# A change to a kernel

A Trainium2 kernel in raw Bass. Each change is traced through the code before it is run; then its result is given, and at the end why.

## The inputs

The reference program's inputs, by name, type and shape:

~~~text
L0_attn_x: float32 [1, 1024, 512]
L0_attn_wq_a: float32 [128, 512]
L0_attn_q_a_ln_w: float32 [128]
L0_attn_wq_b: float32 [4096, 128]
L0_attn_wkv_a: float32 [96, 512]
L0_attn_kv_a_ln_w: float32 [32]
L0_attn_wkv_b: float32 [6144, 32]
L0_attn_wo: float32 [512, 4096]
L0_ffn_gate_w: int32 [1376, 512]
L0_ffn_gate_s: float32 [1]
L0_ffn_up_w: int32 [1376, 512]
L0_ffn_up_s: float32 [1]
L0_ffn_down_w: int32 [512, 1376]
L0_ffn_down_s: float32 [1]
L0_c: float32 [1, 512]
L0_wmod: float32 [512, 3072]
~~~

## The kernel

This version passes the check below. Parts that the changes do not touch are left out, as marked.

~~~python
import concourse.bass as bass
from concourse import mybir
from concourse.alu_op_type import AluOpType as ALU
from contextlib import ExitStack
import math
import numpy as np
F32 = mybir.dt.float32
F32R = mybir.dt.float32r
BF16 = mybir.dt.bfloat16
I32 = mybir.dt.int32
ACT = mybir.ActivationFunctionType
AX = mybir.AxisListType
P = 128
S, D, H = 1024, 512, 32
R, L, HALF = 128, 32, 32
NOPE, VD = 64, 128
I = 1376
G, HG = 8, 4
KR = 2 * HALF + L
KD = D // P
NS = S // P
QB = 512
NQB = S // QB
NC, IT = I // P, I % P
NCH = NC + 1
EPS_RMS, EPS_LN = 1e-6, 1e-5
FLOOR = 0.25
MASKED = -1e30
STEPS = [(qb, kt) for qb in range(NQB) for kt in range((qb + 1) * QB // P)]
NSTEP = len(STEPS)
ADDS = [s for s in range(NSTEP) if STEPS[s][1] > 0]
NADD = len(ADDS)
ROWS = R + KR + 2 * HALF
KV = R + 2 * HALF
COLUMN_PARTS, ROW_PARTS = [1, 0, 4, 3], [2, 5]
def maxima_parts():
    parts = []
    for qt in range(NS):
        for lo in range(0, (qt + 1) * P, 512):
            w = min(512, (qt + 1) * P - lo)
            n = 512 // w
            parts += [(qt, lo, w, h, n) for h in range(0, HG, n)]
    return sorted(parts, key=lambda part: (part[0] >= NS // 2, part[3] + part[4]))
PARTS = maxima_parts()
HANDED = (1,)
def softmax_scale():
    m = 0.1 * math.log(128.0) + 1.0
    return (NOPE + 2 * HALF) ** -0.5 * m * m
def width(s):
    qb, kt = STEPS[s]
    return min(QB, (qb + 1) * QB - kt * P)
def units_of(s):
    return width(s) // P
def first_tile(s):
    return (STEPS[s][0] + 1) * QB // P - units_of(s)
EXPS = [(s, i, min(2, units_of(s) - i)) for s in range(NSTEP) for i in range(0, units_of(s), 2)]
NEXP = len(EXPS)
FIRST_EXP = [min(e for e in range(NEXP) if EXPS[e][0] == s) for s in range(NSTEP)]
LAST_EXP = [max(e for e in range(NEXP) if EXPS[e][0] == s) for s in range(NSTEP)]
DIAGONALS = [s for s in range(NSTEP) if first_tile(s) == STEPS[s][1]]
UNITS = [(s, i) for s in range(NSTEP) for i in range(units_of(s))]
NUNIT = len(UNITS)
VALUE_LAG, ADD_LAG = 3, 2
HELD = [s for s in range(NSTEP - 1) if units_of(s) == 2]
def due(n, lag, held=()):
    after = [s + 1 if s in held else s for s in range(NSTEP)]
    return [((n - lag) // NUNIT * -1, s) for s in range(NSTEP)
            if UNITS.index((after[s], units_of(after[s]) - 1)) == (n - lag) % NUNIT]
VALUES = [due(n, VALUE_LAG, HELD) for n in range(NUNIT)]
SUMS = [due(n, ADD_LAG) for n in range(NUNIT)]
LATE_VALUES = [s for n in range(NUNIT) for ago, s in VALUES[n] if ago]
LATE_SUMS = [s for n in range(NUNIT) for ago, s in SUMS[n] if ago]
def blocks_of(qb):
    return (qb + 1) * QB // P
# ... lines 75 to 84 left out
        self.lnq, self.bias = sem("lnq_scaled"), sem("projection_bias")
# ... lines 86 to 89 left out
        self.pj, self.ss, self.rt, self.inv = sem("projected"), sem("squares"), sem("rms_roots"), sem("rms_inverse")
        self.cr, self.kr, self.t2 = sem("latents_read"), sem("key_made"), sem("latents_turned")
        self.qh, self.ql = sem("latents_high"), sem("latents_low")
        self.wf, self.wh, self.wl = sem("w_folded"), sem("w_high"), sem("w_low")
        self.side, self.free = sem("side_filled"), [sem(f"side_bank{b}_free") for b in range(3)]
# ... lines 95 to 122 left out
        self.lnq = take("lnq", [P, 1])
# ... lines 124 to 153 left out
        self.inverse = take("inverse", [P, QB // L])
        self.RT = take("RT", [P, 4, 512])
        self.RE = take("RE", [P, 2, 512])
        self.WP = take("WP", [P, 2 * P])
# ... lines 158 to 160 left out
        self.WF = take("WF", [P, 3 * P])
# ... lines 162 to 181 left out
        self.key = take("key", [P, 2, KR])
# ... lines 183 to 231 left out
    def take(self, name, shape, dt=F32):
        size = 2 if dt == BF16 else 4
        for n in shape[1:]:
            size *= n
        offset = self.at
        self.at += (size + 31) // 32 * 32
        assert self.at <= 229344, name
        return self.nc.alloc_sbuf_tensor_at(name, shape, dt, offset=offset)
    def hidden_part(self, hl, b):
        whole = self.Q[:, b, hl].rearrange("p f h q -> p (f h q)")
        lo = whole.shape[1] // 2 if b == 0 else 0
        return whole[:, lo:lo + NCH * P].rearrange("p (c n) -> p c n", n=P)
    def key_parts(self, b):
        return self.key[:, b].rearrange("p (n c) -> p c n", c=3)
    def slot(self, s):
        qb, kt = STEPS[s]
        return self.SUM[qb] if kt == 0 else self.PR[:, ADDS.index(s) % 2]
    def out_of(self, g, qb):
        return self.attn[:, g, qb * QB:(qb + 1) * QB]
QUERY_PLACES = [(0.10, ("w", 0), 0.5), (0.105, ("w", 1), 0.15), (0.11, ("w", 2), 0.15), (0.26, ("even", 0), 1.2),
                (0.29, ("odd", 0), 1.2), (0.34, ("lat", 0), 1.3), (0.38, ("split", 0), 0.0),
                (0.47, ("even", 1), 1.2), (0.50, ("odd", 1), 1.2), (0.55, ("lat", 1), 1.3), (0.60, ("split", 1), 0.0)]
WINDOW_US = 57.0
SLACK = 0.04
def maxima_places(begin, end):
    cost = [0.14 + w * n / 960 for _, _, w, _, n in PARTS]
    places = [(begin + (end - begin) * sum(cost[:k]) / sum(cost), ("part", k), cost[k]) for k in range(len(PARTS))]
    return places + [(end + 0.02, ("join",), 0.1), (end + 0.07, ("rows",), 0.3)]
def group_places(g, places):
    return [(place, (name[0], g) + name[1:], 0.0 if name[0] in ("even", "odd") and g in HANDED else busy)
            for place, name, busy in places]
def window_table(w):
    places = []
    if w == G - 1:
        places += group_places(w, [(0.06 + 0.1 * m, ("fold", m), 1.3) for m in range(G)])
        places += group_places(w, [(0.3 + 0.3 * n, ("gate", n), 2.5) for n in range(2)])
        places += group_places(w, [(0.38 + 0.06 * (KD * n + d), ("mod", 2 + n, d), 0.6) for n in range(2) for d in range(KD)])
    else:
        places += group_places(w + 1, maxima_places(0.04, 0.78))
        if w < G - 2:
            places += group_places(w + 2, QUERY_PLACES)
    if w > 0:
        places += [(0.15, ("den", w - 1, 1), 0.7), (0.16, ("inv", w - 1, 1), 0.8), (0.24, ("norm", w - 1, 1), 0.0)]
    places += [(0.42, ("den", w, 0), 0.7), (0.43, ("inv", w, 0), 0.8), (0.50, ("norm", w, 0), 0.0)]
    places.sort(key=lambda x: x[0])
    table = []
    free = 0.0
    for n in range(NUNIT):
        place = (n + 1) / NUNIT
        for ago, s in SUMS[n]:
            if s in ADDS:
                free = max(free, place) + (HG * width(s) / 960 + 0.07) / WINDOW_US
        names = []
        while places and (n == NUNIT - 1 or max(places[0][0], free - SLACK) <= place):
            _, name, busy = places.pop(0)
            names.append(name)
            free = max(free, place) + busy / WINDOW_US
        table.append(names)
    return table
TABLES = [window_table(w) for w in range(G)]
FIRST_FOLDS = [("w", 0, i) for i in range(3)]
FIRST_QUERIES = [[(kind, 0, hf) for kind in ("even", "odd", "lat", "split")] for hf in range(2)]
INPUT_STEPS = {2: FIRST_FOLDS, NS - 3: FIRST_QUERIES[0][0:2], NS - 2: FIRST_QUERIES[0][2:4], NS - 1: [("modrow", 0, 0)]}
FIRST_MAXIMA = [("modrow", 0, 1)]
FIRST_MAXIMA += [key for _, key, _ in sorted(group_places(0, maxima_places(0.04, 0.84)) + group_places(1, QUERY_PLACES),
                                             key=lambda x: x[0])]
BANKED = ("w", "even", "odd", "lat", "part", "rows", "den", "fold", "modrow")
def side_turns():
    order = sum(INPUT_STEPS.values(), []) + FIRST_QUERIES[1] + FIRST_MAXIMA
    for w in range(G):
        for names in TABLES[w]:
            order += names
    order.append(("den", G - 1, 1))
    return {key: n for n, key in enumerate(key for key in order if key[0] in BANKED)}
TURN = side_turns()
DEN0 = {w: TURN[("den", w, 0)] for w in range(G)}
DEN1 = {w: TURN[("den", w, 1)] for w in range(G)}
def bank_of(turn):
    return 5 + turn % 3
def freed(key):
    return TURN[key] // 3 + 1
def sp_program(nc, t, out, M, S_):
    sp = nc.sync
    def wait_free(engine, key):
        engine.wait_ge(S_.free[TURN[key] % 3], freed(key))
    def load_columns(n):
        sp.dma_start(M.mod_c[n], t["wmod_c"][n]).then_inc(S_.wm[n], 16)
    def load_rows(n):
        sp.wait_ge(S_.mc, n + 1)
        sp.dma_start(M.mod_r[n], t["wmod_r"][n]).then_inc(S_.wm[4 + n], 16)
    def load_weights(g):
        if g > 0:
            sp.wait_ge(S_.wl, g)
        sp.dma_start(M.WP[:], t["wq_pe"][g]).then_inc(S_.w, 16)
        sp.dma_start(M.WN[:].rearrange("p h r -> p (h r)"), t["wq_nope"][g]).then_inc(S_.w, 16)
        sp.dma_start(M.WK[:].rearrange("p h r -> p (h r)"), t["wk"][g]).then_inc(S_.w, 16)
    def send_queries(g, hf):
        cols = slice(hf * QB, hf * QB + QB)
        sp.wait_ge(S_.tl, 2 * g + hf + 1)
        if g > 1:
            sp.wait_ge(S_.sc, NEXP * (g - 2) + (FIRST_EXP[4] if hf == 0 else NEXP))
        for h in range(HG):
            sp.dma_start(M.Q[0:KR, g % 2, :, hf, h, :].bitcast(F32),
                         M.TQ[h * L:(h + 1) * L, :, :, cols].bitcast(F32)).then_inc(S_.q[hf][h], 16)
    def send_maxima(g):
        wait_free(sp, ("rows", g))
        sp.dma_start(M.Q[KR:KR + 1, g % 2, 0].rearrange("p f h (n q) -> p (f h n) q", q=P).bitcast(F32),
                     M.NM[:].bitcast(F32)).then_inc(S_.nd, 16)
    def load_wo(m):
        if m >= 2:
            sp.wait_ge(S_.side, TURN[("fold", G - 1, m - 2)] + 1)
        sp.dma_start(M.WO[m % 2], t["wo"][m].rearrange("p (h d) -> p h d", h=HG)).then_inc(S_.wo[m % 2], 16)
    def load_chunk(ch):
        b, m = ch % 2, P if ch < NC else IT
        for k, name in ((0, "gate_w"), (1, "up_w")):
            sp.dma_start(M.WI[:, b, k, :, 0:m], t[name][:, :, ch * P:ch * P + m]).then_inc(S_.fw[b], 16)
        sp.dma_start(M.DI[0:m, b, :], t["down_w"][ch * P:ch * P + m, :]).then_inc(S_.fw[b], 16)
# ... lines 349 to 406 left out
def pe_program(nc, M, PS, S_):
    pe = nc.tensor
    def mod_rows(n, dst):
        pe.wait_ge(S_.wm[4 + n], 16)
        pe.wait_ge(S_.scb, 1)
        for k in range(KD):
            ins = pe.matmul(dst, M.scb[:, k, :], M.mod_r[n][:, k, :], start=(k == 0), stop=(k == KD - 1))
        return ins
    def shift_projected():
        pe.wait_ge(S_.wa, 16)
        pe.wait_ge(S_.mc, 2)
        for k in range(KD):
            ins = pe.matmul(PS[0:1, 5, 0:ROWS], M.mod_col[:, 1, k:k + 1], M.WA[:, k, :], start=(k == 0), stop=(k == KD - 1))
        ins.then_inc(S_.m, 1)
    def turn_inputs(st):
        b = st % 2
        pe.wait_ge(S_.xn, st + 1)
        if st >= 2:
            pe.wait_ge(S_.lo, st - 1)
        for d in range(KD):
            ins = pe.transpose(PS[:, b, d * P:(d + 1) * P], M.x[:, st, d * P:(d + 1) * P], M.ident[:])
        ins.then_inc(S_.tr, 1)
    def project_inputs(st):
# ... lines 430 to 435 left out
        for n, (h, w) in enumerate(((M.hH[:, st], M.WAH), (M.hL[st], M.WAH), (M.hH[:, st], M.WAL))):
            if n == 2:
                pe.wait_ge(S_.wal, 1)
            for k in range(KD):
                pe.matmul(PS[:, 2 + b, 0:ROWS], h[:, k, :], w[:, k, :], start=(n == 0 and k == 0), stop=False)
        pe.wait_ge(S_.one, 2)
        pe.wait_ge(S_.bias, 2)
        for hl in range(2):
            ins = pe.matmul(PS[:, 2 + b, 0:ROWS], M.oner[:], M.bias[:, hl, :], start=False, stop=hl == 1)
        ins.then_inc(S_.pj, 1)
    def turn_latents(st):
        b = st % 2
        half = PS[:, 4, :]
        pe.wait_ge(S_.kr, st + 1)
        if st >= 1:
            pe.wait_ge(S_.ql, st)
        pe.transpose(half[:, 0:P], M.qn[:, b, :], M.ident[:])
        pe.transpose(half[0:KR, P:2 * P], M.key[:, b, :], M.ident[:]).then_inc(S_.t2, 1)
    def side_bank(turn):
        if turn >= 3:
            pe.wait_ge(S_.free[turn % 3], turn // 3)
        return PS[:, bank_of(turn), :]
    def fold_nope(g, i):
        bank = side_bank(TURN[("w", g, i)])
        pe.wait_ge(S_.w, 48 * (g + 1))
        for h in ((0, 1), (2,), (3,))[i]:
            ins = pe.matmul(bank[:, h * L:(h + 1) * L], M.WN[:, h, :], M.WK[:, h, :], start=True, stop=True)
        ins.then_inc(S_.side, 1)
    def project_queries(kind, g, hf):
        block = ("even", "odd", "lat").index(kind)
        cols = slice(hf * 512, hf * 512 + 512)
        bank = side_bank(TURN[(kind, g, hf)])
        pe.wait_ge(S_.wl, g + 1)
        if g == 0:
            pe.wait_ge(S_.ql, NS // 2 * (hf + 1))
        for k, (w, q) in enumerate(((M.WH, M.QNH), (M.WL, M.QNH), (M.WH, M.QNL))):
            ins = pe.matmul(bank, w[:, block * P:(block + 1) * P], q[:, cols], start=(k == 0), stop=(k == 2))
        ins.then_inc(S_.side, 1)
    def maxima_part(g, k):
        qt, lo, w, h0, n = PARTS[k]
        bank = side_bank(TURN[("part", g, k)])
        diagonal = (qt + 1) * P == lo + w
        qs = slice(qt % 4 * P, qt % 4 * P + P)
        for i in range(n):
            pe.wait_ge(S_.q[qt // 4][h0 + i], 16 * (g + 1))
            ins = pe.matmul(bank[:, i * w:(i + 1) * w], M.Q[0:KR, g % 2, 0, qt // 4, h0 + i, qs],
                            M.KH[0:KR, lo:lo + w], start=(i == 0), stop=(i == n - 1 and not diagonal))
        if diagonal:
            corner = bank[:, 0:n * w].rearrange("p (h k) -> p h k", k=w)[:, :, w - P:]
            ins = pe.matmul(corner, M.identb[:], M.maskb[:].unsqueeze(1).broadcast_to([P, n, P]), start=False, stop=True)
        ins.then_inc(S_.side, 1)
    def maxima_rows(g):
        bank = side_bank(TURN[("rows", g)])
        pe.wait_ge(S_.nm, g + 1)
        pe.transpose(bank[0:HG * NS, 0:P], M.NMa[:].rearrange("p f h n -> p (f h n)"), M.ident[:]).then_inc(S_.side, 1)
    def denominator(w, qb):
        bank = side_bank((DEN0, DEN1)[qb][w])
        pe.wait_ge(S_.ad, NADD * w + (3 if qb == 0 else NADD))
        for h in range(HG):
            ins = pe.matmul(bank[h * L:(h + 1) * L, :], M.ones[:], M.SUM[qb][:, h, :], start=True, stop=True)
        ins.then_inc(S_.side, 1)
    def fold_values(m):
        bank = side_bank(TURN[("fold", G - 1, m)])
        pe.wait_ge(S_.wv, 16)
        pe.wait_ge(S_.wo[m % 2], 16 * (m // 2 + 1))
        for h in range(HG):
            ins = pe.matmul(bank[h * L:(h + 1) * L, :], M.WV[:, m, h, :], M.WO[m % 2][:, h, :], start=True, stop=True)
        ins.then_inc(S_.side, 1)
    def side(key):
        kind, g = key[0:2]
        if kind == "w":
            fold_nope(g, key[2])
        elif kind in ("even", "odd", "lat"):
            project_queries(kind, g, key[2])
        elif kind == "part":
            maxima_part(g, key[2])
        elif kind == "rows":
            maxima_rows(g)
        elif kind == "den":
            denominator(g, key[2])
        elif kind == "modrow":
            mod_rows(key[2], side_bank(TURN[key])).then_inc(S_.side, 1)
        elif kind == "fold":
            fold_values(key[2])
    def keep_busy(times):
        for _ in range(times):
            pe.matmul(PS[:, 3, :], M.maskb[:], M.identb[:].unsqueeze(1).broadcast_to([P, HG, P]), start=True, stop=True)
    def scores(w, s, i):
        qb, kt = STEPS[s]
        e = FIRST_EXP[s] + i // 2
        turn = NEXP * w + e
        if i % 2 == 0 and turn >= 2:
            pe.wait_ge(S_.p, turn - 1)
        if s == 0 and i == 0:
            pe.wait_ge(S_.nd, 16 * (w + 1))
        ks = slice(kt * P, (kt + 1) * P)
        q0 = (first_tile(s) + i) * P - qb * QB
        qs = slice(q0, q0 + P)
        dst = PS[:, 2 * (turn % 2) + i % 2, :]
        diagonal = i == 0 and s in DIAGONALS
        pe.matmul(dst, M.KH[0:KR + 1, ks], M.Q[0:KR + 1, w % 2, 0, qb, :, qs], start=True, stop=False)
        pe.matmul(dst, M.KL[0:KR, ks], M.Q[0:KR, w % 2, 0, qb, :, qs], start=False, stop=False)
# ... lines 538 to 542 left out
    def values(w, s):
        qb, kt = STEPS[s]
        wd = width(s)
        pe.wait_ge(S_.p, NEXP * w + LAST_EXP[s] + 1)
        if kt == 0 and 2 * w + qb > 0:
            pe.wait_ge(S_.o, 2 * w + qb)
        for h in range(HG):
            ins = pe.matmul(PS[h * L:(h + 1) * L, 4, QB - wd:QB], M.V[:, kt, :], M.slot(s)[:, h, 0:wd],
                            start=(kt == 0), stop=(kt == blocks_of(qb) - 1))
        ins.then_inc(S_.pv, 1)
# ... lines 553 to 563 left out
        for key in INPUT_STEPS.get(st, ()):
            side(key)
    for key in FIRST_QUERIES[1]:
# ... lines 567 to 570 left out
    for key in FIRST_MAXIMA:
# ... lines 572 to 588 left out
    def products(st):
        b = st % 2
        pe.wait_ge(S_.al, st + 1)
        if st >= 2:
            pe.wait_ge(S_.yr, st - 1)
        for n, (a, w) in enumerate(((M.AH, M.MH), (M.AL, M.MH), (M.AH, M.ML))):
            for g in range(G):
                ins = pe.matmul(PS[:, b, :], a[:, b, g, :], w[:, g, :], start=(n == 0 and g == 0), stop=(n == 2 and g == G - 1))
        ins.then_inc(S_.y, 1)
    def turn_hidden(st):
        b = st % 2
        pe.wait_ge(S_.xn2, st + 1)
        if st >= 2:
            pe.wait_ge(S_.full2, st - 1)
        for d in range(KD):
            ins = pe.transpose(PS[:, 2 + b, d * P:(d + 1) * P], M.xn2[:, b, d * P:(d + 1) * P], M.ident[:])
        ins.then_inc(S_.tr2, 1)
    for b in range(3):
        pe.wait_ge(S_.free[b], (len(TURN) + 2 - b) // 3)
    for st in range(NS):
        products(st)
# ... lines 610 to 628 left out
    def down(st):
        b = st % 2
        if st >= 2:
            pe.wait_ge(S_.yr2, st - 1)
        for rest, chunks in ((0, range(NC)), (1, (NC,))):
            pe.wait_ge(S_.hl, 2 * st + 1 + rest)
            k = IT if rest else P
            for n, (a, w) in enumerate(((M.HH, M.DH), (M.HL, M.DH), (M.HH, M.DL))):
                for ch in chunks:
                    ins = pe.matmul(PS[:, b, :], a[b][0:k, ch, :], w[0:k, ch, :],
                                    start=(n == 0 and ch == 0), stop=(n == 2 and rest == 1))
        ins.then_inc(S_.y2, 1)
# ... lines 641 to 646 left out
def act_program(nc, t, M, PS, S_):
# ... lines 648 to 653 left out
    def root(st):
        act.wait_ge(S_.mv, 2 * st + 2)
        act.activation(M.rstd[:, st:st + 1], M.mv[:, st, 1:2], ACT.Sqrt, bias=M.eps[:, 1:2]).then_inc(S_.sq, 1)
    def weights_modulated():
        act.wait_ge(S_.wa, 16)
        act.wait_ge(S_.mc, 1)
        for k in range(KD):
            ins = act.activation(M.WAH[:, k, :], M.WA[:, k, :], ACT.Copy, scale=M.mod_col[:, 0, k:k + 1])
        ins.then_inc(S_.wah, 1)
    def normalise_input(st):
        act.wait_ge(S_.rs, 2 * st + 2)
        act.activation(M.x[:, st, :], M.x[:, st, :], ACT.Identity, scale=M.rstd[:, st:st + 1],
                       bias=M.shift[:, st:st + 1]).then_inc(S_.xn, 1)
    def h_high(st):
        act.wait_ge(S_.tr, st + 1)
        act.activation(M.hH[:, st].rearrange("p k n -> p (k n)"), PS[:, st % 2, :], ACT.Copy).then_inc(S_.hi, 1)
    def roots(st):
        b = st % 2
        bank = PS[:, 2 + b, :]
        act.wait_ge(S_.pj, st + 1)
        if st >= 2:
            act.wait_ge(S_.cr, st - 1)
        act.activation(M.squares[:, b, 0:R], bank[:, 0:R], ACT.Square, scale=R ** -0.5,
                       accum_out=M.ms[:, b, 0:1]).then_inc(S_.ss, 1)
        act.activation(M.squares[:, b, R:], bank[:, KV:KV + L], ACT.Square, scale=L ** -0.5,
                       accum_out=M.ms[:, b, 1:2]).then_inc(S_.ss, 1)
        act.wait_ge(S_.ss, 2 * st + 2)
        act.activation(M.rms[:, b, :], M.ms[:, b, :], ACT.Sqrt, bias=M.eps[:, 0:1]).then_inc(S_.rt, 1)
    def latents_high(st):
        b = st % 2
        cols = slice(st * P, (st + 1) * P)
        half = PS[:, 4, :]
        act.wait_ge(S_.t2, st + 1)
        act.activation(M.QNH[:, cols], half[:, 0:P], ACT.Copy)
        act.activation(M.KH[0:KR, cols], half[0:KR, P:2 * P], ACT.Copy).then_inc(S_.qh, 1)
    def weights_high(g):
        act.wait_ge(S_.wf, g + 1)
        for i in range(3):
            act.wait_ge(S_.free[TURN[("w", g, i)] % 3], freed(("w", g, i)))
        act.activation(M.WH[:], M.WF[:], ACT.Copy).then_inc(S_.wh, 1)
    def queries_copied(kind, g, hf):
        turn = TURN[(kind, g, hf)]
        act.wait_ge(S_.side, turn + 1)
        act.wait_ge(S_.re, 2 * (2 * g + hf))
        act.activation(M.RT[:, ("even", "odd").index(kind), :], PS[:, bank_of(turn), :], ACT.Copy).then_inc(
            S_.free[turn % 3], 1)
    def latent_high(g, hf):
        turn = TURN[("lat", g, hf)]
        cols = slice(hf * 512, hf * 512 + 512)
        for h in range(HG):
            act.wait_ge(S_.q[hf][h], 16 * g)
        act.wait_ge(S_.side, turn + 1)
        act.activation(M.TQ[:, 2, 0, cols], PS[:, bank_of(turn), :], ACT.Copy).then_inc(S_.lh, 1)
    def split_high(g, hf):
        cols = slice(hf * 512, hf * 512 + 512)
        if g > 0:
            for h in range(HG):
                act.wait_ge(S_.q[hf][h], 16 * g)
        act.wait_ge(S_.re, 2 * (2 * g + hf) + 2)
        act.activation(M.TQ[:, 0:2, 0, cols], M.RE[:], ACT.Copy).then_inc(S_.th, 1)
    def side(key):
        if key[0] == "w" and key[2] == 2:
            weights_high(key[1])
        elif key[0] in ("even", "odd") and key[1] in HANDED:
            queries_copied(key[0], key[1], key[2])
        elif key[0] == "lat" and key[1] in HANDED:
            latent_high(key[1], key[2])
        elif key[0] == "split":
            split_high(key[1], key[2])
    def exponentials(w, e):
        s, i, n = EXPS[e]
        qb, kt = STEPS[s]
        turn = NEXP * w + e
        act.wait_ge(S_.sc, turn + 1)
        if i == 0 and kt == 0:
            if w > 0:
                act.wait_ge(S_.side, (DEN0, DEN1)[qb][w - 1] + 1)
# ... lines 731 to 739 left out
    def empty(w, qb):
        act.wait_ge(S_.pv, NSTEP * w + (4 if qb == 0 else NSTEP))
        act.activation(M.out_of(w, qb), PS[:, 4, :], ACT.Copy).then_inc(S_.o, 1)
# ... lines 743 to 761 left out
        for key in INPUT_STEPS.get(st, ()):
            side(key)
    for key in FIRST_QUERIES[1] + FIRST_MAXIMA:
# ... lines 765 to 776 left out
    def attn_high(st):
        act.wait_ge(S_.no, 2 * (G - 1) + st * P // QB + 1)
        if st >= 2:
            act.wait_ge(S_.y, st - 1)
        act.activation(M.AH[:, st % 2], M.attn[:, :, st * P:(st + 1) * P], ACT.Copy).then_inc(S_.ah, 1)
    def root2(st):
        b = st % 2
        act.wait_ge(S_.mv2, 2 * st + 2)
        act.activation(M.rstd[:, b:b + 1], M.mv[:, b, 1:2], ACT.Sqrt, bias=M.eps[:, 1:2]).then_inc(S_.sq2, 1)
    def modulate2(st):
        b = st % 2
        act.wait_ge(S_.tr2, st + 1)
        if st >= 2:
            act.wait_ge(S_.lo2, st - 1)
        for d in range(KD):
            ins = act.activation(M.full2[:, b, d, :], PS[:, 2 + b, d * P:(d + 1) * P], ACT.Identity,
                                 scale=M.mod_col[:, 2, d:d + 1], bias=M.mod_col[:, 3, d:d + 1])
        ins.then_inc(S_.full2, 1)
# ... lines 795 to 804 left out
    def chunk_high(ch):
        b, m = ch % 2, P if ch < NC else IT
        act.wait_ge(S_.fw[b], 48 * (ch // 2 + 1))
        if ch >= 2:
            act.wait_ge(S_.fu, ch - 1)
        act.activation(M.FH[:, b, :, :, 0:m], M.WI[:, b, :, :, 0:m], ACT.Copy).then_inc(S_.fh, 1)
    def down_high(ch):
        m = P if ch < NC else IT
        act.activation(M.DH[0:m, ch, :], M.DI[0:m, ch % 2, :], ACT.Copy).then_inc(S_.fdh, 1)
    def silu_gate(ch):
        b, m = ch % 2, P if ch < NC else IT
        act.wait_ge(S_.fg, ch + 1)
        if ch >= 1:
            act.wait_ge(S_.fhid, ch)
        act.activation(M.SG[0:m, :].rearrange("p (b n) -> p b n", b=2), PS[0:m, 4 * b:4 * b + 2, :], ACT.Silu,
                       scale=M.ffn_s[0:m, 0:1]).then_inc(S_.fsg, 1)
    def hidden_high(st, rest):
        b = st % 2
        if not rest:
            if st >= 2:
                act.wait_ge(S_.y2, st - 1)
            act.activation(M.HH[b][:, 0:NC, :], M.wide[:, :, st * P:(st + 1) * P], ACT.Copy).then_inc(S_.hh, 1)
        else:
            act.activation(M.HH[b][0:IT, NC, :], M.hid_rest[0:IT, st * P:(st + 1) * P], ACT.Copy).then_inc(S_.hh, 1)
# ... lines 829 to 851 left out
def dve_program(nc, M, PS, S_):
    dve = nc.vector
    def moments(st):
        dve.wait_ge(S_.x[st], 16)
        dve.bn_stats(M.stats[:, st, :], M.x[:, st, :]).then_inc(S_.mv, 1)
        dve.wait_ge(S_.mv, 2 * st + 1)
        dve.bn_aggr(M.mv[:, st, :], M.stats[:, st, :]).then_inc(S_.mv, 1)
    def inverse_root(st):
        dve.wait_ge(S_.sq, st + 1)
        dve.reciprocal(M.rstd[:, st:st + 1], M.rstd[:, st:st + 1]).then_inc(S_.rs, 1)
        dve.wait_ge(S_.rs, 2 * st + 1)
        dve.tensor_scalar(M.shift[:, st:st + 1], M.mv[:, st, 0:1], M.rstd[:, st:st + 1], -1.0, ALU.mult,
                          ALU.mult).then_inc(S_.rs, 1)
    def mod_column(n, d):
        return dve.tensor_tensor_reduce(out=M.mod_c[n][:, d, :], in0=M.mod_c[n][:, d, :], in1=M.c_rows[:], scale=1.0,
                                        scalar=1.0 if n % 2 == 0 else 0.0, op0=ALU.mult, op1=ALU.add,
                                        accum_out=M.mod_col[:, n, d:d + 1])
    def mod_first(n):
        dve.wait_ge(S_.silur, 1)
        dve.wait_ge(S_.wm[n], 16)
        for d in range(KD):
            ins = mod_column(n, d)
        ins.then_inc(S_.mc, 1)
    def mod_late(n, d):
        dve.wait_ge(S_.wm[n], 16)
        mod_column(n, d).then_inc(S_.mc, 1)
    def weights_rest():
        dve.wait_ge(S_.wah, 1)
        for k in range(KD):
            ins = dve.scalar_tensor_tensor(out=M.WAL[:, k, :], in0=M.WA[:, k, :], scalar=M.mod_col[:, 0, k:k + 1],
                                           in1=M.WAH[:, k, :].bitcast(F32), op0=ALU.mult, op1=ALU.subtract)
        ins.then_inc(S_.wal, 1)
    def shift_split():
        dve.wait_ge(S_.m, 1)
        dve.tensor_copy(M.bias[:, 0, :], PS[0:1, 5, 0:ROWS]).then_inc(S_.bias, 1)
        dve.wait_ge(S_.bias, 1)
        dve.tensor_tensor(M.bias[:, 1, :], PS[0:1, 5, 0:ROWS], M.bias[:, 0, :].bitcast(F32), ALU.subtract).then_inc(S_.bias, 1)
    def h_low(st):
        dve.wait_ge(S_.hi, st + 1)
        dve.tensor_tensor(M.hL[st].rearrange("p k n -> p (k n)"), PS[:, st % 2, :],
                          M.hH[:, st].rearrange("p k n -> p (k n)").bitcast(F32), ALU.subtract).then_inc(S_.lo, 1)
    def scale(st):
        b = st % 2
        bank = PS[:, 2 + b, :]
        dve.wait_ge(S_.rt, st + 1)
        dve.reciprocal(M.rms[:, b, :], M.rms[:, b, :]).then_inc(S_.inv, 1)
        if st >= 2:
            dve.wait_ge(S_.t2, st - 1)
            dve.wait_ge(S_.kr, st - 1)
        dve.tensor_tensor(M.rot[:, b, 0, :], bank[:, R:KV], M.rope_k[:, st, 0, :], ALU.mult)
        dve.tensor_tensor(M.rot[:, b, 1, :], bank[:, KV + L:ROWS], M.rope_k[:, st, 1, :], ALU.mult)
        dve.wait_ge(S_.inv, st + 1)
        dve.tensor_scalar(M.qn[:, b, :], bank[:, 0:R], M.rms[:, b, 0:1], None, ALU.mult)
        dve.scalar_tensor_tensor(out=M.key_parts(b)[:, 2], in0=bank[:, KV:KV + L], scalar=M.rms[:, b, 1:2],
                                 in1=M.lnkv[:], op0=ALU.mult, op1=ALU.mult).then_inc(S_.cr, 1)
    def latents_low(st):
        b = st % 2
        cols = slice(st * P, (st + 1) * P)
        half = PS[:, 4, :]
        dve.wait_ge(S_.qh, st + 1)
        dve.tensor_tensor(M.QNL[:, cols], half[:, 0:P], M.QNH[:, cols].bitcast(F32), ALU.subtract)
        dve.tensor_tensor(M.KL[0:KR, cols], half[0:KR, P:2 * P], M.KH[0:KR, cols].bitcast(F32),
                          ALU.subtract).then_inc(S_.ql, 1)
    def weights_folded(g, i):
        turn = TURN[("w", g, i)]
        h0, h1 = ((0, 2), (2, 3), (3, 4))[i]
        if i == 0:
            dve.wait_ge(S_.w, 48 * (g + 1))
            if g == 0:
                dve.wait_ge(S_.lnq, 1)
            if g > 0:
                dve.wait_ge(S_.wl, g)
            dve.tensor_scalar(M.WF[:, 0:2 * P], M.WP[:], M.lnq[:], None, ALU.mult).then_inc(S_.wf, 1)
        dve.wait_ge(S_.side, turn + 1)
        dve.tensor_scalar(M.WF[:, 2 * P + h0 * L:2 * P + h1 * L], PS[:, bank_of(turn), h0 * L:h1 * L], M.lnq[:], None,
                          ALU.mult).then_inc(S_.free[turn % 3], 1)
    def even(g, hf):
        turn = TURN[("even", g, hf)]
        cols = slice(hf * 512, hf * 512 + 512)
        half = 2 * g + hf
        dve.wait_ge(S_.side, turn + 1)
        if half > 0:
            dve.wait_ge(S_.re, 2 * half)
        dve.tensor_tensor(M.RT[:, 0, :], PS[:, bank_of(turn), :], M.cos[:, cols], ALU.mult)
        dve.tensor_tensor(M.RT[:, 3, :], PS[:, bank_of(turn), :], M.sin[:, cols], ALU.mult).then_inc(S_.free[turn % 3], 1)
    def odd(g, hf):
        turn = TURN[("odd", g, hf)]
        cols = slice(hf * 512, hf * 512 + 512)
        dve.wait_ge(S_.side, turn + 1)
        dve.tensor_tensor(M.RT[:, 1, :], PS[:, bank_of(turn), :], M.sin[:, cols], ALU.mult)
        dve.tensor_tensor(M.RT[:, 2, :], PS[:, bank_of(turn), :], M.cos[:, cols], ALU.mult).then_inc(S_.free[turn % 3], 1)
        if (g, hf) == (0, 1):
            for kind in ("even", "odd"):
                dve.wait_ge(S_.free[TURN[(kind, g, hf)] % 3], freed((kind, g, hf)))
            dve.wait_ge(S_.tl, 1)
            dve.tensor_tensor(M.RE[:, 0, :], M.RT[:, 0, :], M.RT[:, 1, :], ALU.subtract).then_inc(S_.re, 1)
            dve.tensor_tensor(M.RE[:, 1, :], M.RT[:, 2, :], M.RT[:, 3, :], ALU.add).then_inc(S_.re, 1)
    def latent(g, hf):
        turn = TURN[("lat", g, hf)]
        cols = slice(hf * 512, hf * 512 + 512)
        if g not in HANDED:
            if g > 0:
                for h in range(HG):
                    dve.wait_ge(S_.q[hf][h], 16 * g)
            dve.wait_ge(S_.side, turn + 1)
            dve.tensor_copy(M.TQ[:, 2, 0, cols], PS[:, bank_of(turn), :]).then_inc(S_.lh, 1)
        dve.wait_ge(S_.lh, 2 * g + hf + 1)
        dve.tensor_tensor(M.TQ[:, 2, 1, cols], PS[:, bank_of(turn), :], M.TQ[:, 2, 0, cols].bitcast(F32),
                          ALU.subtract).then_inc(S_.free[turn % 3], 1)
    def split_low_first(hf):
        cols = slice(hf * 512, hf * 512 + 512)
        dve.wait_ge(S_.free[TURN[("lat", 0, hf)] % 3], freed(("lat", 0, hf)))
        dve.wait_ge(S_.th, hf + 1)
        dve.tensor_tensor(M.TQ[:, 0:2, 1, cols], M.RE[:], M.TQ[:, 0:2, 0, cols].bitcast(F32),
                          ALU.subtract).then_inc(S_.tl, 1)
    def part_reduced(g, k):
        qt, lo, w, h0, n = PARTS[k]
        turn = TURN[("part", g, k)]
        dst = M.NMb[:, h0:h0 + n, qt % 4] if lo > 0 else M.NMa[:, qt // 4, h0:h0 + n, qt % 4]
        dve.wait_ge(S_.side, turn + 1)
        dve.tensor_reduce(dst, PS[:, bank_of(turn), 0:n * w].rearrange("p (h k) -> p h k", k=w), axis=AX.X, op=ALU.max,
                          negate=True).then_inc(S_.free[turn % 3], 1)
    def join(g):
        for k in (len(PARTS) - 3, len(PARTS) - 2, len(PARTS) - 1):
            dve.wait_ge(S_.free[TURN[("part", g, k)] % 3], freed(("part", g, k)))
        dve.tensor_tensor(M.NMa[:, 1], M.NMa[:, 1], M.NMb[:], ALU.min).then_inc(S_.nm, 1)
    def rows_copied(g):
        turn = TURN[("rows", g)]
        dve.wait_ge(S_.side, turn + 1)
        if g > 0:
            dve.wait_ge(S_.nd, 16 * g)
        dve.tensor_copy(M.NM[:], PS[0:HG * NS, bank_of(turn), 0:P]).then_inc(S_.free[turn % 3], 1)
    def gate_copied(key):
        turn = TURN[key]
        dve.wait_ge(S_.side, turn + 1)
        dve.tensor_copy((M.gate_a, M.gate_b)[key[2]][:], PS[:, bank_of(turn), :]).then_inc(S_.free[turn % 3], 1)
    def sums_copied(w, qb):
        turn = (DEN0, DEN1)[qb][w]
        dve.wait_ge(S_.side, turn + 1)
        if 2 * w + qb > 0:
            dve.wait_ge(S_.no, 2 * w + qb)
        dve.transpose(M.RD[:], PS[:, bank_of(turn), :]).then_inc(S_.free[turn % 3], 1)
    def invert(w, qb):
        half = 2 * w + qb
        dve.wait_ge(S_.free[(DEN0, DEN1)[qb][w] % 3], freed(("den", w, qb)))
        dve.reciprocal(M.inverse[:], M.RD[:].rearrange("p (n l) -> p n l", l=L)[:, :, 0]).then_inc(S_.rd, 1)
        dve.wait_ge(S_.rd, 2 * half + 1)
        dve.transpose(M.RD[:].rearrange("p (n l) -> p n l", l=L),
                      M.inverse[:].unsqueeze(2).broadcast_to([P, QB // L, L])).then_inc(S_.rd, 1)
    def fold_copied(m):
        turn = TURN[("fold", G - 1, m)]
        dve.wait_ge(S_.side, turn + 1)
        if m == 0:
            dve.wait_ge(S_.sc, NEXP * (G - 1))
        dve.tensor_copy(M.MH[:, m, :], PS[:, bank_of(turn), :]).then_inc(S_.mh, 1)
        dve.wait_ge(S_.mh, m + 1)
        dve.tensor_tensor(M.ML[:, m, :], PS[:, bank_of(turn), :], M.MH[:, m, :].bitcast(F32),
                          ALU.subtract).then_inc(S_.free[turn % 3], 1)
    def floor_gate(n):
        gate = (M.gate_a, M.gate_b)[n]
        size, twice = M.floor[:, 0, :], M.floor[:, 1, :]
        dve.scalar_tensor_tensor(out=size, in0=gate[:], scalar=-1.0, in1=gate[:], op0=ALU.mult, op1=ALU.max).then_inc(S_.gt, 1)
        dve.tensor_scalar(twice, gate[:], 0.0, 2.0, ALU.is_ge, ALU.mult).then_inc(S_.gt, 1)
        dve.wait_ge(S_.gt, 4 * n + 2)
        dve.tensor_scalar(size, size, FLOOR, None, ALU.max).then_inc(S_.gt, 1)
        dve.wait_ge(S_.gt, 4 * n + 3)
        dve.scalar_tensor_tensor(out=gate[:], in0=twice, scalar=-1.0, in1=size, op0=ALU.add, op1=ALU.mult).then_inc(S_.gt, 1)
        dve.wait_ge(S_.gt, 4 * n + 4)
    def side(key):
        kind, g = key[0:2]
        if kind == "w":
            weights_folded(g, key[2])
        elif kind == "even" and g not in HANDED:
            even(g, key[2])
        elif kind == "odd" and g not in HANDED:
            odd(g, key[2])
        elif kind == "lat":
            latent(g, key[2])
        elif kind == "split" and (g, key[2]) == (0, 1):
            split_low_first(key[2])
        elif kind == "part":
            part_reduced(g, key[2])
        elif kind == "join":
            join(g)
        elif kind == "rows":
            rows_copied(g)
        elif kind == "mod":
            mod_late(key[2], key[3])
        elif kind == "modrow":
            gate_copied(key)
        elif kind == "den":
            sums_copied(g, key[2])
        elif kind == "inv":
            invert(g, key[2])
        elif kind == "fold":
            fold_copied(key[2])
        elif kind == "gate":
            floor_gate(key[2])
    def add(w, s):
        qb, kt = STEPS[s]
        wd = width(s)
        j = ADDS.index(s)
        dve.wait_ge(S_.p, NEXP * w + LAST_EXP[s] + 1)
        if kt == 1:
            dve.wait_ge(S_.pv, NSTEP * w + s)
        if NADD * w + j > 0:
            dve.wait_ge(S_.ad, NADD * w + j)
        sums = M.SUM[qb][:, :, QB - wd:QB]
        dve.tensor_tensor(sums, sums, M.slot(s)[:, :, 0:wd], ALU.add).then_inc(S_.ad, 1)
# ... lines 1061 to 1078 left out
    for st in range(NS + 1):
# ... lines 1080 to 1092 left out
        if st == 1:
            dve.tensor_scalar(M.lnq[:], M.lnq[:], softmax_scale(), None, ALU.mult).then_inc(S_.lnq, 1)
        if st == NS - 3:
            dve.wait_ge(S_.tables, 32)
        for key in INPUT_STEPS.get(st, ()):
            side(key)
    for key in FIRST_QUERIES[1] + FIRST_MAXIMA:
# ... lines 1100 to 1109 left out
    def attn_low(st):
        dve.wait_ge(S_.ah, st + 1)
        dve.tensor_tensor(M.AL[:, st % 2], M.attn[:, :, st * P:(st + 1) * P], M.AH[:, st % 2].bitcast(F32),
                          ALU.subtract).then_inc(S_.al, 1)
    def gated(st):
        b = st % 2
        dve.wait_ge(S_.y, st + 1)
        if st >= 2:
            dve.wait_ge(S_.yg, st - 1)
        dve.tensor_tensor(M.Y[:, b], PS[:, b, :], M.gate_a[:], ALU.mult).then_inc(S_.yr, 1)
    def normalise2(st):
        b = st % 2
# ... lines 1122 to 1130 left out
        dve.tensor_scalar(M.xn2[:, b, :], M.x1[:, st, :], M.mv[:, b, 0:1], M.rstd[:, b:b + 1],
                          ALU.subtract, ALU.mult).then_inc(S_.xn2, 1)
    def h2_high(st):
        dve.wait_ge(S_.full2, st + 1)
        dve.tensor_copy(M.h2H[:, :, st * P:(st + 1) * P], M.full2[:, st % 2]).then_inc(S_.hi2, 1)
# ... lines 1136 to 1146 left out
    def chunk_low(ch):
        b, m = ch % 2, P if ch < NC else IT
        dve.wait_ge(S_.fh, ch + 1)
        dve.tensor_tensor(M.FL[:, b, :, :, 0:m], M.WI[:, b, :, :, 0:m], M.FH[:, b, :, :, 0:m].bitcast(F32),
                          ALU.subtract).then_inc(S_.fl, 1)
    def down_low(ch):
        m = P if ch < NC else IT
        dve.wait_ge(S_.fdh, ch + 1)
        dve.tensor_tensor(M.DL[0:m, ch, :], M.DI[0:m, ch % 2, :], M.DH[0:m, ch, :].bitcast(F32),
                          ALU.subtract).then_inc(S_.fdl, 1)
    def hidden(ch):
        b, m = ch % 2, P if ch < NC else IT
        dve.wait_ge(S_.fsg, ch + 1)
        dve.wait_ge(S_.fu, ch + 1)
        dve.scalar_tensor_tensor(
            out=M.wide[:, ch, :] if ch < NC else M.hid_rest[0:m, :],
            in0=PS[0:m, 4 * b + 2:4 * b + 4, :].rearrange("p b n -> p (b n)"), scalar=M.ffn_s[0:m, 1:2],
            in1=M.SG[0:m, :], op0=ALU.mult, op1=ALU.mult).then_inc(S_.fhid, 1)
    def hidden_low(st, rest):
        b = st % 2
        dve.wait_ge(S_.hh, 2 * st + 1 + rest)
        if not rest:
            dve.tensor_tensor(M.HL[b][:, 0:NC, :], M.wide[:, :, st * P:(st + 1) * P], M.HH[b][:, 0:NC, :].bitcast(F32),
                              ALU.subtract).then_inc(S_.hl, 1)
        else:
            dve.tensor_tensor(M.HL[b][0:IT, NC, :], M.hid_rest[0:IT, st * P:(st + 1) * P],
                              M.HH[b][0:IT, NC, :].bitcast(F32), ALU.subtract).then_inc(S_.hl, 1)
    def gated2(st):
        b = st % 2
        dve.wait_ge(S_.y2, st + 1)
        if st >= 2:
            dve.wait_ge(S_.ot, st - 1)
        dve.scalar_tensor_tensor(out=M.Y2[:, b], in0=PS[:, b, :], scalar=M.ffn_s[:, 2:3], in1=M.gate_b[:],
                                 op0=ALU.mult, op1=ALU.mult).then_inc(S_.yr2, 1)
    chunk_low(0)
    normalise2(NS - 1)
# ... lines 1183 to 1199 left out
def pool_program(nc, M, S_):
# ... lines 1201 to 1221 left out
    def keys(st):
        b = st % 2
        rot = M.rot[:, b].rearrange("p r (c n) -> p r c n", c=2)
        pool.wait_ge(S_.cr, st + 1)
        pool.tensor_copy(M.V[:, st, :], M.key_parts(b)[:, 2])
        pool.tensor_tensor(M.key_parts(b)[:, 0:2], rot[:, 0], rot[:, 1], ALU.add).then_inc(S_.kr, 1)
    def weights_low(g):
        pool.wait_ge(S_.wh, g + 1)
        pool.tensor_tensor(M.WL[:], M.WF[:], M.WH[:].bitcast(F32), ALU.subtract).then_inc(S_.wl, 1)
    def rotate(g, hf):
        half = 2 * g + hf
        for kind in ("even", "odd"):
            pool.wait_ge(S_.free[TURN[(kind, g, hf)] % 3], freed((kind, g, hf)))
        pool.wait_ge(S_.tl, half)
        pool.tensor_tensor(M.RE[:, 0, :], M.RT[:, 0, :], M.RT[:, 1, :], ALU.subtract).then_inc(S_.re, 1)
        pool.tensor_tensor(M.RE[:, 1, :], M.RT[:, 2, :], M.RT[:, 3, :], ALU.add).then_inc(S_.re, 1)
    def rotate_even(g, hf):
        cols = slice(hf * 512, hf * 512 + 512)
        half = 2 * (g - 1) + hf
        pool.wait_ge(S_.free[TURN[("even", g, hf)] % 3], freed(("even", g, hf)))
        pool.tensor_tensor(M.RT[:, 3, :], M.RT[:, 0, :], M.sin[:, cols], ALU.mult).then_inc(S_.rp, 1)
        pool.wait_ge(S_.rp, 4 * half + 1)
        pool.tensor_tensor(M.RT[:, 0, :], M.RT[:, 0, :], M.cos[:, cols], ALU.mult).then_inc(S_.rp, 1)
    def rotate_odd(g, hf):
        cols = slice(hf * 512, hf * 512 + 512)
        half = 2 * (g - 1) + hf
        pool.wait_ge(S_.free[TURN[("odd", g, hf)] % 3], freed(("odd", g, hf)))
        pool.tensor_tensor(M.RT[:, 2, :], M.RT[:, 1, :], M.cos[:, cols], ALU.mult).then_inc(S_.rp, 1)
        pool.wait_ge(S_.rp, 4 * half + 3)
        pool.tensor_tensor(M.RT[:, 1, :], M.RT[:, 1, :], M.sin[:, cols], ALU.mult).then_inc(S_.rp, 1)
        pool.wait_ge(S_.rp, 4 * half + 4)
        pool.wait_ge(S_.tl, 2 * g + hf)
        pool.tensor_tensor(M.RE[:, 0, :], M.RT[:, 0, :], M.RT[:, 1, :], ALU.subtract).then_inc(S_.re, 1)
        pool.tensor_tensor(M.RE[:, 1, :], M.RT[:, 2, :], M.RT[:, 3, :], ALU.add).then_inc(S_.re, 1)
    def split_low(g, hf):
        cols = slice(hf * 512, hf * 512 + 512)
        pool.wait_ge(S_.free[TURN[("lat", g, hf)] % 3], freed(("lat", g, hf)))
        pool.wait_ge(S_.th, 2 * g + hf + 1)
        pool.tensor_tensor(M.TQ[:, 0:2, 1, cols], M.RE[:], M.TQ[:, 0:2, 0, cols].bitcast(F32),
                           ALU.subtract).then_inc(S_.tl, 1)
    def normalise(w, qb):
        pool.wait_ge(S_.o, 2 * w + qb + 1)
        pool.wait_ge(S_.rd, 2 * (2 * w + qb + 1))
        pool.tensor_tensor(M.out_of(w, qb), M.out_of(w, qb), M.RD[:], ALU.mult).then_inc(S_.no, 1)
    def side(key):
        kind, g = key[0:2]
        if kind == "w" and key[2] == 2:
            weights_low(g)
        elif kind == "even" and g in HANDED:
            rotate_even(g, key[2])
        elif kind == "odd" and g in HANDED:
            rotate_odd(g, key[2])
        elif kind == "odd" and (g, key[2]) != (0, 1):
            rotate(g, key[2])
        elif kind == "split" and (g, key[2]) != (0, 1):
            split_low(g, key[2])
        elif kind == "norm":
            normalise(g, key[2])
    for st in range(NS + 1):
        if st < NS:
            keys(st)
        if st == NS - 3:
            pool.wait_ge(S_.tables, 32)
        for key in INPUT_STEPS.get(st, ()):
            side(key)
    for key in FIRST_QUERIES[1] + FIRST_MAXIMA:
        side(key)
    for w in range(G):
        for n in range(NUNIT):
            for name in TABLES[w][n]:
                side(name)
# ... lines 1293 to 1312 left out
def build(nc, t, out):
    with ExitStack() as top:
        S_ = Signals(lambda name: top.enter_context(nc.semaphore(name)))
        PS = top.enter_context(nc.psum_tensor("PS", [P, 8, 512], F32))
        M = Memory(nc)
        sp_program(nc, t, out, M, S_)
        act_program(nc, t, M, PS, S_)
        pool_program(nc, M, S_)
        dve_program(nc, M, PS, S_)
        pe_program(nc, M, PS, S_)
        nc.all_engine_barrier()
def rotary_tables():
    dim, base, factor, orig = 2 * HALF, 10000.0, 128.0, 1024
    def corr(r):
        return dim * math.log(orig / (r * 2 * math.pi)) / (2 * math.log(base))
    low, high = max(math.floor(corr(32.0)), 0), min(math.ceil(corr(1.0)), dim - 1)
    hi = high + 0.001 if low == high else float(high)
    ramp = np.clip((np.arange(dim // 2, dtype=np.float32) - low) / (hi - low), 0.0, 1.0)
    keep = 1.0 - ramp
    extra = 1.0 / base ** (np.arange(0, dim, 2, dtype=np.float32) / dim)
    inv = extra / factor * (1.0 - keep) + extra * keep
    freqs = np.outer(np.arange(S, dtype=np.float32), inv)
    return np.cos(freqs).astype(np.float32), np.sin(freqs).astype(np.float32)
def kernel(**inputs):
# ... lines 1337 to 1346 left out
    t = {
        "x": a["L0_attn_x"][0],
        "c": a["L0_c"].reshape(KD, P).T,
        "c_rows": np.tile(a["L0_c"], (P, 1)),
# ... lines 1351 to 1354 left out
        "lnkv": np.tile(a["L0_attn_kv_a_ln_w"], (P, 1)),
        "ffn_s": np.tile(np.concatenate([a["L0_ffn_gate_s"], a["L0_ffn_up_s"], a["L0_ffn_down_s"]]), (P, 1)),
        "cos": np.tile(cosT, (4, 1)),
        "sin": np.tile(sinT, (4, 1)),
# ... lines 1359 to 1371 left out
    for name, v in t.items():
        v = np.ascontiguousarray(v)
        arrays["in_" + name] = v
        aps[name] = nc.dram_tensor("in_" + name, v.shape, mybir.dt.from_np(v.dtype), kind="ExternalInput").ap()
    out = nc.dram_tensor("out_0", (S, D), F32, kind="ExternalOutput").ap()
# ... lines 1377 to 1380 left out
~~~

## The check

Each version is built for the chip and then run in the instruction-level simulator with its race detector on. The run must end, and the outputs must be finite and agree with the reference within bounds. A version can fail by a data race, a semaphore race, a deadlock, NaN or inf, wrong values, a read of memory that it has not written, or a refusal by the build. The simulator fills memory that was never written with NaN and refuses most reads of bytes that still belong to an earlier tile. The race detector takes semaphore waits and drains, with what follows from them, as order. Queue order serves between TensorE's matmuls and transposes, except in the row-tile case below; on another engine it does not order a compute instruction's write after an earlier compute instruction's read, whatever the distance. It also counts as data races, when nothing orders them, two engines on one PSUM bank and 32-partition quadrant, reads included; two matmuls from different row tiles of one tiling mode into one bank and quadrant; and two Pool instructions in which different Q7 cores both read or both write the same 16 partitions, the cores being counted from each operand's start partition. A wait on an engine's compute instruction covers its earlier compute instructions. Most reads of SBUF or PSUM bytes last written under another tensor's name are refused, padding included.

## Change 1, to the kernel above

~~~diff
--- before.py
+++ after.py
@@ -248,7 +248,7 @@
         return self.SUM[qb] if kt == 0 else self.PR[:, ADDS.index(s) % 2]
     def out_of(self, g, qb):
         return self.attn[:, g, qb * QB:(qb + 1) * QB]
-QUERY_PLACES = [(0.10, ("w", 0), 0.5), (0.105, ("w", 1), 0.15), (0.11, ("w", 2), 0.15), (0.26, ("even", 0), 1.2),
+QUERY_PLACES = [(0.10, ("w",), 0.8), (0.26, ("even", 0), 1.2),
                 (0.29, ("odd", 0), 1.2), (0.34, ("lat", 0), 1.3), (0.38, ("split", 0), 0.0),
                 (0.47, ("even", 1), 1.2), (0.50, ("odd", 1), 1.2), (0.55, ("lat", 1), 1.3), (0.60, ("split", 1), 0.0)]
 WINDOW_US = 57.0
@@ -287,9 +287,18 @@
             names.append(name)
             free = max(free, place) + busy / WINDOW_US
         table.append(names)
+    for n in range(NUNIT):
+        for name in [x for x in table[n] if x[0] == "den"]:
+            inverse = ("inv",) + name[1:]
+            for names in table:
+                if inverse in names:
+                    names.remove(inverse)
+            table[n].remove(name)
+            m = min(m for m in range(n, NUNIT) if VALUES[m])
+            table[m] = [name] + table[m] + [inverse]
     return table
 TABLES = [window_table(w) for w in range(G)]
-FIRST_FOLDS = [("w", 0, i) for i in range(3)]
+FIRST_FOLDS = [("w", 0)]
 FIRST_QUERIES = [[(kind, 0, hf) for kind in ("even", "odd", "lat", "split")] for hf in range(2)]
 INPUT_STEPS = {2: FIRST_FOLDS, NS - 3: FIRST_QUERIES[0][0:2], NS - 2: FIRST_QUERIES[0][2:4], NS - 1: [("modrow", 0, 0)]}
 FIRST_MAXIMA = [("modrow", 0, 1)]
@@ -455,10 +464,10 @@
         if turn >= 3:
             pe.wait_ge(S_.free[turn % 3], turn // 3)
         return PS[:, bank_of(turn), :]
-    def fold_nope(g, i):
-        bank = side_bank(TURN[("w", g, i)])
+    def fold_nope(g):
+        bank = side_bank(TURN[("w", g)])
         pe.wait_ge(S_.w, 48 * (g + 1))
-        for h in ((0, 1), (2,), (3,))[i]:
+        for h in range(HG):
             ins = pe.matmul(bank[:, h * L:(h + 1) * L], M.WN[:, h, :], M.WK[:, h, :], start=True, stop=True)
         ins.then_inc(S_.side, 1)
     def project_queries(kind, g, hf):
@@ -504,7 +513,7 @@
     def side(key):
         kind, g = key[0:2]
         if kind == "w":
-            fold_nope(g, key[2])
+            fold_nope(g)
         elif kind in ("even", "odd", "lat"):
             project_queries(kind, g, key[2])
         elif kind == "part":
@@ -688,8 +697,7 @@
         act.activation(M.KH[0:KR, cols], half[0:KR, P:2 * P], ACT.Copy).then_inc(S_.qh, 1)
     def weights_high(g):
         act.wait_ge(S_.wf, g + 1)
-        for i in range(3):
-            act.wait_ge(S_.free[TURN[("w", g, i)] % 3], freed(("w", g, i)))
+        act.wait_ge(S_.free[TURN[("w", g)] % 3], freed(("w", g)))
         act.activation(M.WH[:], M.WF[:], ACT.Copy).then_inc(S_.wh, 1)
     def queries_copied(kind, g, hf):
         turn = TURN[(kind, g, hf)]
@@ -712,7 +720,7 @@
         act.wait_ge(S_.re, 2 * (2 * g + hf) + 2)
         act.activation(M.TQ[:, 0:2, 0, cols], M.RE[:], ACT.Copy).then_inc(S_.th, 1)
     def side(key):
-        if key[0] == "w" and key[2] == 2:
+        if key[0] == "w":
             weights_high(key[1])
         elif key[0] in ("even", "odd") and key[1] in HANDED:
             queries_copied(key[0], key[1], key[2])
@@ -912,19 +920,17 @@
         dve.tensor_tensor(M.QNL[:, cols], half[:, 0:P], M.QNH[:, cols].bitcast(F32), ALU.subtract)
         dve.tensor_tensor(M.KL[0:KR, cols], half[0:KR, P:2 * P], M.KH[0:KR, cols].bitcast(F32),
                           ALU.subtract).then_inc(S_.ql, 1)
-    def weights_folded(g, i):
-        turn = TURN[("w", g, i)]
-        h0, h1 = ((0, 2), (2, 3), (3, 4))[i]
-        if i == 0:
-            dve.wait_ge(S_.w, 48 * (g + 1))
-            if g == 0:
-                dve.wait_ge(S_.lnq, 1)
-            if g > 0:
-                dve.wait_ge(S_.wl, g)
-            dve.tensor_scalar(M.WF[:, 0:2 * P], M.WP[:], M.lnq[:], None, ALU.mult).then_inc(S_.wf, 1)
+    def weights_folded(g):
+        turn = TURN[("w", g)]
+        dve.wait_ge(S_.w, 48 * (g + 1))
+        if g == 0:
+            dve.wait_ge(S_.lnq, 1)
+        if g > 0:
+            dve.wait_ge(S_.wl, g)
+        dve.tensor_scalar(M.WF[:, 0:2 * P], M.WP[:], M.lnq[:], None, ALU.mult).then_inc(S_.wf, 1)
         dve.wait_ge(S_.side, turn + 1)
-        dve.tensor_scalar(M.WF[:, 2 * P + h0 * L:2 * P + h1 * L], PS[:, bank_of(turn), h0 * L:h1 * L], M.lnq[:], None,
-                          ALU.mult).then_inc(S_.free[turn % 3], 1)
+        dve.tensor_scalar(M.WF[:, 2 * P:3 * P], PS[:, bank_of(turn), 0:P], M.lnq[:], None, ALU.mult).then_inc(
+            S_.free[turn % 3], 1)
     def even(g, hf):
         turn = TURN[("even", g, hf)]
         cols = slice(hf * 512, hf * 512 + 512)
@@ -1020,7 +1026,7 @@
     def side(key):
         kind, g = key[0:2]
         if kind == "w":
-            weights_folded(g, key[2])
+            weights_folded(g)
         elif kind == "even" and g not in HANDED:
             even(g, key[2])
         elif kind == "odd" and g not in HANDED:
@@ -1265,7 +1271,7 @@
         pool.tensor_tensor(M.out_of(w, qb), M.out_of(w, qb), M.RD[:], ALU.mult).then_inc(S_.no, 1)
     def side(key):
         kind, g = key[0:2]
-        if kind == "w" and key[2] == 2:
+        if kind == "w":
             weights_low(g)
         elif kind == "even" and g in HANDED:
             rotate_even(g, key[2])
~~~

### Trace

1. Hunks in order.
- `QUERY_PLACES`: three keys `("w", i)` become `("w",)` with busy 0.8; affects `TURN`, banks 5-7 and `free[0..2]`.
- `window_table`: each `den` moves to the front of the first unit m >= n with `VALUES[m]`, and its `inv` to that unit's end.
- `FIRST_FOLDS`: one key `("w", 0)`.
- `fold_nope` (PE): four heads into one bank, one increment of `side`.
- PE `side`: drops `key[2]`.
- `weights_high` (ACT): one wait on `free` instead of three.
- ACT `side`: drops `key[2]`.
- `weights_folded` (DVE): two `tensor_scalar`s, the second over `WF[:, 2P:3P]`.
- DVE and Pool `side`: drop `key[2]`.

2. Key shapes. `(name[0], g) + name[1:]` turns `("w",)` into `("w", g)`, matching `TURN[("w", g)]` and `FIRST_FOLDS`. `kind, g = key[0:2]` accepts a pair. In every printed `side`, "w" takes the first branch, so `key[2]` is not evaluated for it. The unit loops of PE, ACT and DVE are left out.

3. The turn count. Every group gives up two turns. The opening becomes w 0, even 1, odd 2, lat 3, so banks 5, 6, 7, 5. Does anything count on the old numbers? `bank_of`, `freed`, `DEN0`, `DEN1` and the final `(len(TURN) + 2 - b) // 3` all derive from `TURN`; the last is the number of turns congruent to b. Turn 0 takes bank 5 with no `free` wait, and `shift_projected` used bank 5. PE passes `pe.wait_ge(S_.bias, 2)` in `project_inputs` before the side work of st = 2, and bias 2 is the second DVE read of bank 5. Closed.

4. `fold_nope`. Head h writes columns 32h to 32h+31, so 0 to 127, within one bank. Four starts in one bank: does a later one destroy an earlier result? The Trainium skill on PSUM says that `first_mm` clears bits, not data, and each group here is a single matmul. All four read `M.WN[:, h, :]` and `M.WK[:, h, :]` from the same partitions, so it is one row tile. DVE waits `side >= turn + 1`, and that increment sits on the fourth matmul; the wait covers the earlier three. The read `PS[:, bank, 0:P]` is exactly the 128 columns written.

5. `WF`, `WH` and `WL`. The first `tensor_scalar` writes columns 0-255 (`wf`), the second 256-383 (`free`). ACT waits for `wf >= g + 1` and for `freed(("w", g))`, so all 384 columns are ready. The three removed waits guarded three writes that are now one. May ACT overwrite `WH` while PE still reads the previous group's? The `free` increment follows DVE's wait on the fold's `side`, and PE issues the fold after those projections; matmuls complete in order. Pool waits `wh` before it writes `WL`. The next `WF` write waits `wl >= g`, which follows Pool's read and, through `wh`, ACT's. `load_weights(g)` also waits `wl`, which follows the fold's reads of WN and WK.

6. The den loop. Unit counts 4,3,2,1,4,4,4,4,4,3,2,1 give NUNIT 36, and last-unit indices 3,6,8,9,13,17,21,25,29,32,34,35. With lag 3 and steps 2 and 10 held, `VALUES` is non-empty at units 2, 6, 9, 12, 16, 20, 24, 28, 32 and 35. Since 35 is among them, `min` never gets an empty range. When the outer loop reaches m it meets the moved den again, removes both entries, finds the same m and reinserts them, so nothing is duplicated or lost.

7. Where the dens land. `(den, w-1, 1)` has place 0.15; the first unit with (n+1)/36 >= 0.15 is n = 5 (0.167). Filling by hand for a middle window: `free` is about 0.163 after unit 4, and 0.163 - 0.04 is below 0.167, so den is taken at 5 and moves to 6. `(den, w, 0)` has place 0.42, n = 15 at the earliest. By hand, `free` is about 0.494 after unit 15, so it falls at 16 and stays; a small arithmetic error could make that 17, hence m = 20. Windows 0, 6 and 7 carry other loads, but the earliest units are the same.

8. Is a den now ahead of its sums? Adds of steps 10 and 11 occur at units 0 and 1 of the next window, and steps 1 to 3 at units 8, 10, 11. `denominator` waits `ad >= 10(w-1) + 10` at unit 6, and `10w + 3` at unit 16 or later. These adds precede it in DVE's table order. The add of step 1 needs `pv` from `values(w, 0)` at unit 6, which waits on `o`, not on the new den.

9. Does ACT deadlock on a late den? `exponentials` for step 4 of window w waits `side >= DEN1[w-1] + 1`. Its first exp is number 6; PE needs that only for exp 8, unit 14 (`S_.p >= turn - 1`). The den sits at PE unit 6, and even at 9 or 12 it would come first. For step 0 of window w+1, `DEN0[w]` lies in window w. These waits also keep `SUM` from being overwritten before the den reads it. The omitted part of `exponentials` cannot be judged.

10. `sums_copied` at the front of a unit: it waits `no >= 2w + qb`. For `(w, 0)` that needs `norm(w-1, 1)`, place 0.24, by hand unit 8 or 9, well before 16. For `(w-1, 1)` it needs `norm(w-1, 0)` of the earlier window. So moving den ahead of its unit's other names does not jump over its norm.

11. `inv` at the end of the unit: may Pool's `normalise` come first? For qb 1, inv is at 6 and norm at 8 or later. For qb 0, inv is at 16 and norm at 17 or later; for the middle window about 21. If inv were at 20 and norm earlier, Pool would stall on `rd`. The DVE entries between, such as `lat` half 1 or `part`, do not need a later Pool action there: `even` half 1 needs only `re` from half 0, already queued before. No cycle follows.

12. `RD` and `inverse` stay intact between `sums_copied` and `invert`: in that stretch only these functions and `normalise` touch them. `reciprocal` waits `freed(den)`, and the previous transpose's read of `inverse` is ordered through `rd`, Pool's `no` and DVE's wait on `no`.

13. Side semaphores. ACT and DVE both increment `free[b]`, but PE waits `turn // 3` before refilling that bank, so increments on one semaphore are chained. `join` waits exact counts of the last three parts, and the last part covers earlier DVE writes. No ambiguous wait appears.

14. No fault was found. The riskiest access is ACT's read of all of `WF` behind one wait, closed by `act.wait_ge(S_.free[TURN[("w", g)] % 3], freed(("w", g)))`; the riskiest reordering is den before its unit's other work, closed by units 6 and 16 lying after the needed adds and norms. The remaining doubt is the omitted unit loops. The forecast is a pass.

Verdict before the run: it passes the check (chance of passing: 85 in 100).

### Result

The version passed the check. It also gave the right result on a Trainium2 chip.

## Why change 1 passed

A near version deadlocked:

~~~text
DeadlockException: Deadlock detected!
simulate(): machine quiescent with 8 timeline(s) still parked — deadlock:
  Core 0: DVE waits for an instruction of its own.
  Core 0: DVE is stuck at I-2164 (Reciprocal, kernel.py:998): side_bank2_free (Sem158) is 36 and must be >= 37. DVE I-2169 (StreamTranspose, kernel.py:994) would add 1, but comes 3 instructions after this wait, on the same engine; 94 more instructions would add to it.
  Core 0: ACT is stuck at I-647 (EventSemaphore, just before kernel.py:742): scores (Sem175) is 24 and must be >= 25. PE I-4502 (Matmult, kernel.py:542) would add 1, but comes 5 instructions after I-4497, where PE is stuck; 135 more instructions would add to it.
[cut]
~~~

From that version to this one:

~~~diff
--- before.py
+++ after.py
@@ -290,6 +290,11 @@
     for n in range(NUNIT):
         for name in [x for x in table[n] if x[0] == "den"]:
+            inverse = ("inv",) + name[1:]
+            for names in table:
+                if inverse in names:
+                    names.remove(inverse)
             table[n].remove(name)
-            table[min(m for m in range(n, NUNIT) if VALUES[m])].insert(0, name)
+            m = min(m for m in range(n, NUNIT) if VALUES[m])
+            table[m] = [name] + table[m] + [inverse]
     return table
 TABLES = [window_table(w) for w in range(G)]
~~~

The riskiest place is the pair `den` and `inv` on DVE. The loop moves a `den` forward to the next unit with `VALUES[m]`. `invert` waits `free` for `freed(("den", w, qb))`, and the only instruction that gives that increment is the `dve.transpose` in `sums_copied`, on the same queue. An `inv` left in an earlier unit therefore waits for an instruction behind it.

The near version moved `den` only. By hand in window 1, `den` and `inv` of key (0, 1) both fall in unit 5; `VALUES` is empty there, so `den` goes to the front of unit 6 and `inv` stays. The message shows this: the Reciprocal needs `side_bank2_free` 37, and the StreamTranspose that would add it "comes 3 instructions after this wait, on the same engine". A value of 37 on bank 2 means turn 110; window 1 begins at turn 102, and `scores` at 24 with `NEXP` 20 is also window 1. The key is likely (0, 1), since the message does not name it.

`table[m] = [name] + table[m] + [inverse]` keeps `inv` behind `den` in one unit. The rule, from the code and the message: an engine cannot wait on its own later increment.

The trace in hindsight. The forecast was right. Steps 6 and 7 decided it: the `VALUES` units recount correctly, and `den` is taken at 5 and moves to 6. The figures of step 7 for `free` are slightly high: a recount for window 1 gives about 0.160 after unit 4, not 0.163, because the last part placed there is 384 wide and costs 0.54, and about 0.491 after unit 15, not 0.494. The units do not change. Step 6 says both entries are removed and reinserted, but the trace never states why: `inv` left in unit 5 would wait on DVE's own later transpose. Step 11 tests `inv` only against Pool's norm, and step 14 ranks `WF` and the norms as the risks. Steps 2, 9 and 12 lean on unit loops, `exponentials` and `Memory` lines left out; steps 10 and 11 rest on hand-placed units. The pass settles these for the simulator; the chip's right result is stated separately.

To carry over. When a change moves one entry of a per-engine schedule later, find every wait on that same engine for its increment, and check that the waiting entry still comes behind it.
